# A change to a kernel

A Trainium2 kernel in raw Bass for eight cores. Each change is traced through the code before it is run; then its result is given, and at the end why.

## The inputs

From the reference program:

~~~python
kernel_name = 'mk_seq_postln_d1_jaxref_1024_752de4'
def setup_inputs(seed: int = 0):
    np.random.seed(seed)
    _w = jnp.asarray
    def _L0_attn_setup():
        import jax, jax.numpy as jnp
        import numpy as np
        D_MODEL = 1024
        B, S = (4, 4096)
        def _linear_scan(x_scan, a):
            def combine(l, r):
                al, xl = l
                ar, xr = r
                return (al * ar, ar * xl + xr)
            _, h = jax.lax.associative_scan(combine, (a, x_scan), axis=1)
            return h
        key = jax.random.key(seed)
        ks = jax.random.split(key, 4)
        scale = 1.0 / np.sqrt(D_MODEL)
        return {'x': jax.random.normal(ks[0], (B, S, D_MODEL), dtype=jnp.float32), 'Wg': jax.random.normal(ks[1], (D_MODEL, D_MODEL), dtype=jnp.float32) * scale, 'bg': jnp.zeros((D_MODEL,), dtype=jnp.float32), 'Wv': jax.random.normal(ks[2], (D_MODEL, D_MODEL), dtype=jnp.float32) * scale, 'bv': jnp.zeros((D_MODEL,), dtype=jnp.float32), 'Wd': jax.random.normal(ks[3], (D_MODEL, D_MODEL), dtype=jnp.float32) * scale, 'bd': jnp.ones((D_MODEL,), dtype=jnp.float32)}
    _L0_attn_in = _L0_attn_setup()
    def _L0_ffn_setup():
        import jax, jax.numpy as jnp
        import numpy as np
        DIM = 1024
        def _reference_tuple_inner(x, W_r, W_k, W_v, mu_r, mu_k):
            B, T, C = x.shape
            x_prev = jnp.concatenate([jnp.zeros((B, 1, C), x.dtype), x[:, :-1, :]], axis=1)
            xr = mu_r * x + (1.0 - mu_r) * x_prev
            xk = mu_k * x + (1.0 - mu_k) * x_prev
            r = jax.nn.sigmoid(jnp.einsum('btc,dc->btd', xr, W_r))
            k = jnp.einsum('btc,dc->btd', xk, W_k)
            k_act = jnp.square(jax.nn.relu(k))
            out = r * jnp.einsum('btc,dc->btd', k_act, W_v)
            new_state = x[:, -1, :]
            return (out, new_state)
        key = jax.random.key(seed)
        ks = jax.random.split(key, 6)
        B, T, C = (8, 2048, DIM)
        x = jax.random.normal(ks[0], (B, T, C), dtype=jnp.float32)
        s = 1.0 / np.sqrt(C)
        W_r = jax.random.uniform(ks[1], (C, C), jnp.float32, -s, s)
        W_k = jax.random.uniform(ks[2], (C, C), jnp.float32, -s, s)
        W_v = jax.random.uniform(ks[3], (C, C), jnp.float32, -s, s)
        mu_r = jax.random.uniform(ks[4], (C,), jnp.float32)
        mu_k = jax.random.uniform(ks[5], (C,), jnp.float32)
        return {'x': x, 'W_r': W_r, 'W_k': W_k, 'W_v': W_v, 'mu_r': mu_r, 'mu_k': mu_k}
    _L0_ffn_in = _L0_ffn_setup()
    _d = {
        "L0_attn_x": _L0_attn_in["x"],
        "L0_attn_Wg": _L0_attn_in["Wg"],
        "L0_attn_bg": _L0_attn_in["bg"],
        "L0_attn_Wv": _L0_attn_in["Wv"],
        "L0_attn_bv": _L0_attn_in["bv"],
        "L0_attn_Wd": _L0_attn_in["Wd"],
        "L0_attn_bd": _L0_attn_in["bd"],
        "L0_ffn_W_r": _L0_ffn_in["W_r"],
        "L0_ffn_W_k": _L0_ffn_in["W_k"],
        "L0_ffn_W_v": _L0_ffn_in["W_v"],
        "L0_ffn_mu_r": _L0_ffn_in["mu_r"],
        "L0_ffn_mu_k": _L0_ffn_in["mu_k"],
    }
    _x0 = _d["L0_attn_x"]
    _d["L0_attn_x"] = jax.random.normal(jax.random.fold_in(jax.random.key(seed), 1), (8, 4096, 1024), dtype=_x0.dtype)
    del _x0
    return _d
~~~

## The kernel

This version passes the check below.

~~~python
import contextlib
import numpy as np
import concourse.bass as bass
import concourse.mybir as mybir
from concourse.bass_utils import run_bass_kernel_spmd
F32 = mybir.dt.float32
BF16 = mybir.dt.bfloat16
AF = mybir.ActivationFunctionType
ALU = mybir.AluOpType
D = 1024
NB = 8
T = 8
N = 512
SEQ = T * N
EPS = 1e-5
UNITS = [(t, k) for k in range(NB) for t in (0, 1)] + [(t, k) for t in range(2, T) for k in range(NB)]
UIDX = {tk: u for u, tk in enumerate(UNITS)}
NU = len(UNITS)
NSLOT = NU + NB * T
END = NSLOT + 7
STAT_AT = {0: 17, 1: 22, 2: 27}
STAT_AT.update({t: 8 * t + 9 for t in range(3, T)})
STAT_AT.update({T + t: NU + 8 * t + 9 for t in range(T)})
Q_STATS = {s: q for q, s in STAT_AT.items()}
Q_FIRST = {s + 1: q for q, s in STAT_AT.items()}
Q_SECOND = {s + 2: q for q, s in STAT_AT.items()}
Q_THIRD = {s + 3: q for q, s in STAT_AT.items()}
Q_FOURTH = {s + 4: q for q, s in STAT_AT.items()}
SUM_AT = {}
SQ_AT = {}
for t in range(T):
    for k in range(4):
        free = {1: 18, 2: 23}.get(t, 0)
        SUM_AT.setdefault(max(free, UIDX[(t, 4 + k)] + 1), []).append((t, k))
        SQ_AT.setdefault(max(free, UIDX[(t, 2 * k + 1)] + 2), []).append((t, k))
        SUM_AT.setdefault(NU + 8 * t + 8, []).append((T + t, k))
        SQ_AT.setdefault(NU + 8 * t + (7, 8, 9, 9)[k], []).append((T + t, k))
MIX_AT = {}
for k in range(NB):
    MIX_AT.setdefault(NU - 8 + k, []).append((0, k))
for t in range(1, T):
    for k in range(NB):
        MIX_AT.setdefault(NU + 8 * (t - 1) + min(k, 6), []).append((t, k))
ZUSE = {0: (0, 1), 1: (1, 1), 2: (2, 1), 3: (0, 2), 4: (1, 2), 5: (0, 3), 6: (1, 3), 7: (0, 4)}
def build_nc():
    nc = bass.Bass("TRN2", target_bir_lowering=False)
    xt = nc.dram_tensor("xt", [T, 128, NB * N], F32, kind="ExternalInput").ap()
    wg_d = nc.dram_tensor("wg", [128, 8192], F32, kind="ExternalInput").ap()
    wv_d = nc.dram_tensor("wv", [128, 8192], F32, kind="ExternalInput").ap()
    wd_d = nc.dram_tensor("wd", [128, 8192], F32, kind="ExternalInput").ap()
    wr_d = nc.dram_tensor("wr", [128, 8192], F32, kind="ExternalInput").ap()
    wk_d = nc.dram_tensor("wk", [128, 8192], F32, kind="ExternalInput").ap()
    wo_d = nc.dram_tensor("wvf", [128, 8192], F32, kind="ExternalInput").ap()
    bpk_d = nc.dram_tensor("bpk", [128, 40], F32, kind="ExternalInput").ap()
    yt = nc.dram_tensor("yt", [T, 128, NB * N], F32, kind="ExternalOutput").ap()
    y1d = nc.dram_tensor("y1d", [128, NB * SEQ], F32, kind="Internal").ap()
    y1d3 = y1d.rearrange("p (k n) -> p k n", k=NB)
    es = contextlib.ExitStack()
    with es:
        def sb(name, shape, dt, stack=es):
            return stack.enter_context(nc.sbuf_tensor(name, shape, dt))
        wrb = sb("wrb", [128, 8192], BF16)
        wkb = sb("wkb", [128, 8192], BF16)
        wob = sb("wob", [128, 8192], BF16)
        z0 = sb("z0", [128, NB * (N + 1)], F32)
        z1 = sb("z1", [128, NB * (N + 1)], F32)
        xbf = [sb("xbf0", [128, NB * N], BF16), sb("xbf1", [128, NB * N], BF16)]
        xra = sb("xra", [128, NB * N], BF16)
        y1a = sb("y1a", [128, NB * (N + 1)], F32)
        dif = sb("dif", [128, 2 * N], F32)
        zs = sb("zs", [128, 4 * N], BF16)
        zq = sb("zq", [128, NB * N], BF16)
        var = sb("var", [128, N], F32)
        bpk = sb("bpk_s", [128, 40], F32)
        ones = sb("ones", [128, 128], BF16)
        carry = sb("carry", [128, NB], F32)
        eps = sb("eps", [128, 1], F32)
        part_a = contextlib.ExitStack()
        wgb = sb("wgb", [128, 8192], BF16, part_a)
        wvb = sb("wvb", [128, 8192], BF16, part_a)
        wdb = sb("wdb", [128, 8192], BF16, part_a)
        xres = sb("xres", [128, 4 * N], F32, part_a)
        sg = sb("sg", [128, 3 * N], F32, part_a)
        aa = sb("aa", [128, 3 * N], F32, part_a)
        part_a.close()
        rb = [sb("r0", [128, NB * N], F32), sb("r1", [128, NB * N], F32)]
        kab = [sb("kab0", [128, NB * N], BF16), sb("kab1", [128, NB * N], BF16)]
        xrb = sb("xrb", [128, NB * N], BF16)
        rl = sb("rl", [128, 2 * N], F32)
        bank = [es.enter_context(nc.psum_tensor(f"b{i}", [128, N], F32)) for i in range(6)]
        psm = es.enter_context(nc.psum_tensor("psm", [128, N], F32))
        psq = es.enter_context(nc.psum_tensor("psq", [128, N], F32))
        def sem(name):
            return es.enter_context(nc.semaphore(name))
        s_const, s_bpk = sem("const"), sem("bpk_in")
        s_wa = [sem(f"wa{k}") for k in range(NB)]
        s_wr, s_wk, s_wo = sem("wr_in"), sem("wk_in"), sem("wo_in")
        s_xbf = [sem(f"xbf{i}_in") for i in range(3)]
        s_xres = [sem(f"xres{i}_in") for i in range(4)]
        s_st = [[sem(f"z{i}_out{h}") for h in range(2)] for i in range(3)]
        s_y1 = [sem(f"y1_{k}_in") for k in range(NB)]
        s_yo = [[sem(f"y{i}_out{h}") for h in range(2)] for i in range(2)]
        s_trio, s_grp, s_stat = sem("trio"), sem("grp"), sem("stat")
        s_sg, s_tv, s_sd = sem("sg_done"), sem("tv_done"), sem("sd_done")
        s_msq, s_rs, s_zq = sem("msq"), sem("rs"), sem("zq_done")
        s_rl, s_kab, s_r = sem("rl_done"), sem("kab_done"), sem("r_done")
        s_xs, s_scan, s_var, s_sub, s_app = sem("xs"), sem("scan"), sem("var_done"), sem("sub"), sem("app")
        s_dif, s_mix, s_om = sem("dif_done"), sem("mix"), sem("om")
        s_aff, s_car, s_z, s_zs, s_res = sem("aff"), sem("car"), sem("z_add"), sem("zs_done"), sem("res_add")
        block = es.enter_context(nc.Block())
        zx = wkb[:, :].bitcast(F32)
        y1buf = [y1a, z1]
        xk = [xbf[0], xbf[1]]
        xr = [xra, xrb]
        xin = [xbf[0], xbf[1], xra]
        def blk(t, k):
            return t[:, k * N:(k + 1) * N]
        def ring(t, i, n):
            return t[:, (i % n) * N:(i % n + 1) * N]
        def zcols(q, lo, hi):
            if q >= T:
                return rb[(q - T) % 2][:, lo * N:hi * N]
            if ZUSE[q][0] == 2:
                return zx[:, lo * N:hi * N]
            return (z0, z1)[ZUSE[q][0]][:, lo * N:hi * N]
        def z3(q, h):
            return zcols(q, 4 * h, 4 * h + 4).rearrange("p (k n) -> p k n", k=4)
        def y1now(t, k):
            return y1buf[t % 2][:, k * (N + 1) + 1:(k + 1) * (N + 1)]
        def y1prev(t, k):
            return y1buf[t % 2][:, k * (N + 1):k * (N + 1) + N]
        mean4 = bass.AP(psm, 0, [[N, 128], [0, 4], [1, N]])
        rstd4 = bass.AP(psq, 0, [[N, 128], [0, 4], [1, N]])
        def wt(w, k, kc):
            return w[:, (k * 8 + kc) * 128:(k * 8 + kc + 1) * 128]
        @block.sync
        def _(sp):
            sp.dma_start(out=bpk[:, :], in_=bpk_d).then_inc(s_bpk, 16)
            def load_res(u):
                t, k = UNITS[u]
                if u >= 4:
                    sp.wait_ge(s_z, u - 3)
                sp.dma_start(out=ring(xres, u, 4), in_=xt[t][:, k * N:(k + 1) * N]).then_inc(s_xres[u % 4], 16)
            def load_y1(t, k):
                b, n = ZUSE[t]
                sp.wait_ge(s_st[b][k // 4], 16 * n)
                if t == 0:
                    sp.wait_ge(s_const, 4)
                    sp.dma_start(out=y1now(0, k), in_=y1d3[:, k, 0:N]).then_inc(s_y1[k], 16)
                    return
                b, n = ZUSE[t - 1]
                sp.wait_ge(s_st[b][k // 4], 16 * n)
                if t == 1:
                    sp.wait_ge(s_st[1][0], 16 * ZUSE[6][1])
                    sp.wait_ge(s_st[1][1], 16 * ZUSE[6][1])
                else:
                    sp.wait_ge(s_res, 8 * (t - 2) + k + 1)
                sp.dma_start(out=y1buf[t % 2][:, k * (N + 1):(k + 1) * (N + 1)],
                             in_=y1d3[:, k, t * N - 1:(t + 1) * N]).then_inc(s_y1[k], 16)
            def store(q, h):
                sp.wait_ge(s_app, 2 * q + h + 1)
                if q < T:
                    sp.dma_start(out=y1d3[:, 4 * h:4 * h + 4, q * N:(q + 1) * N],
                                 in_=z3(q, h)).then_inc(s_st[ZUSE[q][0]][h], 16)
                else:
                    sp.dma_start(out=yt[q - T][:, 4 * h * N:(4 * h + 4) * N],
                                 in_=zcols(q, 4 * h, 4 * h + 4)).then_inc(s_yo[(q - T) % 2][h], 16)
            for u in range(3):
                load_res(u)
            for s in range(END):
                if s + 3 < NU:
                    load_res(s + 3)
                if s in Q_THIRD:
                    store(Q_THIRD[s], 0)
                if s in Q_FOURTH:
                    store(Q_FOURTH[s], 1)
                if s == 40:
                    for k in range(NB):
                        load_y1(0, k)
                if s == NU - 1:
                    for k in range(NB):
                        load_y1(1, k)
                if s >= NU and (s - NU) // 8 + 1 < T:
                    t, j = (s - NU) // 8 + 1, (s - NU) % 8
                    if t >= 2:
                        for k in ((0, 1, 2), (3, 4), (5, 6, 7))[j] if j < 3 else ():
                            load_y1(t, k)
            for i in range(2):
                for h in range(2):
                    sp.wait_ge(s_yo[i][h], 16 * (T // 2))
        @block.gpsimd
        def _(g):
            g.memset(ones[:, :], 1.0 / D).then_inc(s_const, 1)
            g.memset(carry[:, :], 0.0).then_inc(s_const, 1)
            g.memset(eps[:, :], EPS).then_inc(s_const, 1)
            g.memset(bass.AP(y1a, 0, [[NB * (N + 1), 128], [N + 1, NB]]), 0.0).then_inc(s_const, 1)
            def load_x(t, h):
                if t >= 3:
                    last = UIDX[(t - 3, NB - 1)]
                    g.wait_ge(s_trio, 3 * last + 3)
                g.dma_start(out=xin[t % 3][:, 4 * h * N:(4 * h + 4) * N],
                            in_=xt[t][:, 4 * h * N:(4 * h + 4) * N]).then_inc(s_xbf[t % 3], 16)
            def load_wa(k):
                cols = slice(k * 1024, (k + 1) * 1024)
                g.dma_start(out=wgb[:, cols], in_=wg_d[:, cols]).then_inc(s_wa[k], 16)
                g.dma_start(out=wvb[:, cols], in_=wv_d[:, cols]).then_inc(s_wa[k], 16)
                g.dma_start(out=wdb[:, cols], in_=wd_d[:, cols]).then_inc(s_wa[k], 16)
            load_x(0, 0)
            load_x(0, 1)
            load_wa(0)
            load_x(1, 0)
            load_x(1, 1)
            for k in range(1, NB):
                load_wa(k)
                if k == 4:
                    load_x(2, 0)
                    load_x(2, 1)
            def affine(u):
                g.wait_ge(s_sd, u + 1)
                g.tensor_scalar(out=ring(aa, u, 3), in0=ring(aa, u, 3), scalar1=0.998, scalar2=0.001,
                                op0=ALU.mult, op1=ALU.add).then_inc(s_aff, 1)
            def z_add(u):
                t, k = UNITS[u]
                g.wait_ge(s_scan, u + 1)
                zb = zcols(t, k, k + 1)
                g.tensor_copy(out=carry[:, k:k + 1], in_=zb[:, N - 1:N]).then_inc(s_car, 1)
                g.wait_ge(s_car, u + 1)
                g.wait_ge(s_xres[u % 4], 16 * (u // 4 + 1))
                g.tensor_tensor(out=zb, in0=zb, in1=ring(xres, u, 4), op=ALU.add).then_inc(s_z, 1)
            def pair_sum(q, k):
                if q < T:
                    g.wait_ge(s_z, UIDX[(q, 4 + k)] + 1)
                else:
                    g.wait_ge(s_res, 8 * (q - T) + 4 + k + 1)
                if q >= 1:
                    g.wait_ge(s_stat, q)
                g.tensor_tensor(out=blk(zs, k), in0=zcols(q, k, k + 1), in1=zcols(q, 4 + k, 5 + k),
                                op=ALU.add).then_inc(s_zs, 1)
            def res_add(t, k):
                g.wait_ge(s_om, 8 * t + k + 1)
                zb = blk(rb[t % 2], k)
                g.tensor_tensor(out=zb, in0=zb, in1=y1now(t, k), op=ALU.add).then_inc(s_res, 1)
            for s in range(END):
                if s < NU:
                    affine(s)
                if 1 <= s <= NU:
                    z_add(s - 1)
                if NU < s <= NSLOT:
                    t, j = (s - 1 - NU) // 8, (s - 1 - NU) % 8
                    for i in range(3 * j, 3 * j + 3):
                        if i >= 16:
                            res_add(t, i - 16)
                for q, k in SUM_AT.get(s, ()):
                    pair_sum(q, k)
                if s in (16, 17, 25, 33, 41):
                    t = {16: 3, 17: 4, 25: 5, 33: 6, 41: 7}[s]
                    load_x(t, 0)
                    load_x(t, 1)
                if s == 19:
                    for c in range(4):
                        cols = slice(c * 2048, (c + 1) * 2048)
                        g.dma_start(out=wrb[:, cols], in_=wr_d[:, cols]).then_inc(s_wr, 16)
                if s == 21:
                    for c in range(4):
                        cols = slice(c * 2048, (c + 1) * 2048)
                        g.dma_start(out=wob[:, cols], in_=wo_d[:, cols]).then_inc(s_wo, 16)
                if s == 35:
                    g.wait_ge(s_st[2][0], 16)
                    g.wait_ge(s_st[2][1], 16)
                    for c in range(4):
                        cols = slice(c * 2048, (c + 1) * 2048)
                        g.dma_start(out=wkb[:, cols], in_=wk_d[:, cols]).then_inc(s_wk, 16)
        @block.scalar
        def _(a):
            a.wait_ge(s_bpk, 16)
            a.wait_ge(s_const, 4)
            def evac(u):
                t, k = UNITS[u]
                b = 3 * (u % 2)
                if u >= 3:
                    a.wait_ge(s_scan, u - 2)
                a.wait_ge(s_trio, 3 * u + 1)
                a.activation(out=ring(sg, u, 3), in_=bank[b][:, :], func=AF.Sigmoid,
                             bias=bpk[:, k:k + 1]).then_inc(s_sg, 1)
                a.wait_ge(s_trio, 3 * u + 2)
                a.activation(out=bank[b + 1][:, :], in_=bank[b + 1][:, :], func=AF.Tanh,
                             bias=bpk[:, 8 + k:9 + k]).then_inc(s_tv, 1)
                a.wait_ge(s_trio, 3 * u + 3)
                a.activation(out=ring(aa, u, 3), in_=bank[b + 2][:, :], func=AF.Sigmoid,
                             bias=bpk[:, 16 + k:17 + k]).then_inc(s_sd, 1)
            def square(q, p):
                if q < T:
                    a.wait_ge(s_z, UIDX[(q, 2 * p + 1)] + 1)
                else:
                    a.wait_ge(s_res, 8 * (q - T) + 2 * p + 2)
                if q >= 1:
                    a.wait_ge(s_stat, q)
                a.activation(out=zq[:, 2 * p * N:(2 * p + 2) * N], in_=zcols(q, 2 * p, 2 * p + 2),
                             func=AF.Square).then_inc(s_zq, 1)
            def square_mean(q):
                a.wait_ge(s_stat, q + 1)
                a.activation(out=var[:, :], in_=psm[:, :], func=AF.Square).then_inc(s_msq, 1)
            def rstd(q):
                a.wait_ge(s_var, q + 1)
                a.activation(out=var[:, :], in_=var[:, :], func=AF.Ln, bias=eps[:, 0:1]).then_inc(s_msq, 1)
                a.wait_ge(s_msq, 2 * q + 2)
                a.activation(out=psq[:, :], in_=var[:, :], func=AF.Exp, scale=-0.5).then_inc(s_rs, 1)
            def relu(n):
                t, k = n // 8, n % 8
                gidx = 24 * t + k
                a.wait_ge(s_grp, gidx + 1)
                if n >= 2:
                    a.wait_ge(s_kab, n - 1)
                a.activation(out=ring(rl, n, 2), in_=bank[gidx % 6][:, :], func=AF.Relu).then_inc(s_rl, 1)
            def relu_square(n):
                t, k = n // 8, n % 8
                a.wait_ge(s_rl, n + 1)
                if t >= 2:
                    a.wait_ge(s_grp, 24 * (t - 2) + 24)
                a.activation(out=blk(kab[t % 2], k), in_=ring(rl, n, 2), func=AF.Square).then_inc(s_kab, 1)
            def gate(n):
                t, k = n // 8, n % 8
                gidx = 24 * t + 8 + k
                a.wait_ge(s_grp, gidx + 1)
                if t >= 2:
                    a.wait_ge(s_yo[t % 2][k // 4], 16 * (t // 2))
                a.activation(out=blk(rb[t % 2], k), in_=bank[gidx % 6][:, :], func=AF.Sigmoid).then_inc(s_r, 1)
            for s in range(END):
                if s in Q_FIRST:
                    square_mean(Q_FIRST[s])
                if s < NU:
                    evac(s)
                elif s < NSLOT:
                    t, j = (s - NU) // 8, (s - NU) % 8
                    for i in range(3 * j, 3 * j + 3):
                        if i < 8:
                            relu(8 * t + i)
                            if i >= 1:
                                relu_square(8 * t + i - 1)
                        elif i < 16:
                            if i == 8:
                                relu_square(8 * t + 7)
                            gate(8 * t + i - 8)
                for q, p in SQ_AT.get(s, ()):
                    square(q, p)
                if s in Q_FIRST:
                    rstd(Q_FIRST[s])
        @block.vector
        def _(v):
            v.wait_ge(s_bpk, 16)
            v.wait_ge(s_const, 4)
            def product(u):
                b = 3 * (u % 2)
                v.wait_ge(s_sg, u + 1)
                v.wait_ge(s_tv, u + 1)
                v.tensor_tensor(out=ring(sg, u, 3), in0=ring(sg, u, 3), in1=bank[b + 1][:, :],
                                op=ALU.mult).then_inc(s_xs, 1)
            def scan(u):
                t, k = UNITS[u]
                v.wait_ge(s_aff, u + 1)
                v.wait_ge(s_xs, u + 1)
                if t >= 1:
                    v.wait_ge(s_car, UIDX[(t - 1, k)] + 1)
                b, n = ZUSE[t]
                if n >= 2:
                    v.wait_ge(s_st[b][k // 4], 16 * (n - 1))
                v.tensor_tensor_scan(out=zcols(t, k, k + 1), data0=ring(aa, u, 3), data1=ring(sg, u, 3),
                                     initial=carry[:, k:k + 1], op0=ALU.mult, op1=ALU.add).then_inc(s_scan, 1)
            def variance(q):
                v.wait_ge(s_msq, 2 * q + 1)
                v.tensor_tensor(out=var[:, :], in0=psq[:, :], in1=var[:, :],
                                op=ALU.subtract).then_inc(s_var, 1)
            def centre(q, h):
                v.wait_ge(s_zs, 4 * q + 4)
                v.wait_ge(s_zq, 4 * q + 4)
                v.tensor_tensor(out=z3(q, h), in0=z3(q, h), in1=mean4, op=ALU.subtract).then_inc(s_sub, 1)
            def scale(q, h):
                v.wait_ge(s_rs, q + 1)
                v.wait_ge(s_sub, 2 * q + h + 1)
                v.tensor_tensor(out=z3(q, h), in0=z3(q, h), in1=rstd4, op=ALU.mult).then_inc(s_app, 1)
            def mix(t, k):
                n = 8 * t + k
                v.wait_ge(s_y1[k], 16 * (t + 1))
                v.tensor_tensor(out=ring(dif, n, 2), in0=y1now(t, k), in1=y1prev(t, k),
                                op=ALU.subtract).then_inc(s_dif, 1)
                v.wait_ge(s_dif, n + 1)
                if t < 2:
                    v.wait_ge(s_trio, 3 * UIDX[(6 + t, NB - 1)] + 3)
                else:
                    v.wait_ge(s_grp, 24 * (t - 2) + 8)
                v.scalar_tensor_tensor(out=blk(xk[t % 2], k), in0=ring(dif, n, 2), scalar=bpk[:, 32 + k:33 + k],
                                       in1=y1prev(t, k), op0=ALU.mult, op1=ALU.add).then_inc(s_mix, 1)
                if t == 1:
                    v.wait_ge(s_z, NU)
                elif t >= 2:
                    v.wait_ge(s_grp, 24 * (t - 2) + 16)
                v.scalar_tensor_tensor(out=blk(xr[t % 2], k), in0=ring(dif, n, 2), scalar=bpk[:, 24 + k:25 + k],
                                       in1=y1prev(t, k), op0=ALU.mult, op1=ALU.add).then_inc(s_mix, 1)
            def gated(t, k):
                gidx = 24 * t + 16 + k
                v.wait_ge(s_r, 8 * t + k + 1)
                v.wait_ge(s_grp, gidx + 1)
                zb = blk(rb[t % 2], k)
                v.tensor_tensor(out=zb, in0=zb, in1=bank[gidx % 6][:, :], op=ALU.mult).then_inc(s_om, 1)
            for s in range(END):
                if s in Q_FIRST:
                    variance(Q_FIRST[s])
                if s < NU:
                    product(s)
                    scan(s)
                elif s < NSLOT:
                    t, j = (s - NU) // 8, (s - NU) % 8
                    for i in range(3 * j, 3 * j + 3):
                        if i >= 16:
                            gated(t, i - 16)
                if s in Q_FIRST:
                    centre(Q_FIRST[s], 0)
                if s in Q_SECOND:
                    centre(Q_SECOND[s], 1)
                if s in Q_THIRD:
                    scale(Q_THIRD[s], 0)
                if s in Q_FOURTH:
                    scale(Q_FOURTH[s], 1)
                for t, k in MIX_AT.get(s, ()):
                    mix(t, k)
        @block.tensor
        def _(p):
            p.wait_ge(s_const, 4)
            def trio(u):
                t, k = UNITS[u]
                b = 3 * (u % 2)
                p.wait_ge(s_wa[k], 48)
                p.wait_ge(s_xbf[t % 3], 32 * (t // 3 + 1))
                for gi, (w, freed) in enumerate(((wgb, s_sg), (wvb, s_xs), (wdb, s_sd))):
                    if u >= 2:
                        p.wait_ge(freed, u - 1)
                    for kc in range(NB):
                        mm = p.matmul(out=bank[b + gi][:, :], lhsT=wt(w, k, kc), rhs=blk(xin[t % 3], kc),
                                      start=(kc == 0), stop=(kc == NB - 1))
                    mm.then_inc(s_trio, 1)
            def group(t, i):
                gidx = 24 * t + i
                kind, k = i // 8, i % 8
                old = gidx - 6
                if old < 0:
                    u = NU - 2 + gidx // 3
                    p.wait_ge((s_sg, s_xs, s_sd)[gidx % 3], u + 1)
                else:
                    p.wait_ge((s_rl, s_r, s_om)[old % 24 // 8], 8 * (old // 24) + old % 8 + 1)
                w = (wkb, wrb, wob)[kind]
                rhs = (xk[t % 2], xr[t % 2], kab[t % 2])[kind]
                if t == 0 and k == 0:
                    p.wait_ge((s_wk, s_wr, s_wo)[kind], 64)
                for kc in range(NB):
                    if kind == 0 and k == 0:
                        p.wait_ge(s_mix, 16 * t + 2 * kc + 1)
                    if kind == 1 and k == 0:
                        p.wait_ge(s_mix, 16 * t + 2 * kc + 2)
                    if kind == 2 and k == 0:
                        p.wait_ge(s_kab, 8 * t + kc + 1)
                    mm = p.matmul(out=bank[gidx % 6][:, :], lhsT=wt(w, k, kc), rhs=blk(rhs, kc),
                                  start=(kc == 0), stop=(kc == NB - 1))
                mm.then_inc(s_grp, 1)
            def stats(q):
                if q >= 1:
                    p.wait_ge(s_app, 2 * q)
                for k in range(4):
                    p.wait_ge(s_zs, 4 * q + k + 1)
                    p.matmul(out=psm[:, :], lhsT=ones[:, :], rhs=blk(zs, k), start=(k == 0), stop=(k == 3))
                for k in range(NB):
                    p.wait_ge(s_zq, 4 * q + k // 2 + 1)
                    mm = p.matmul(out=psq[:, :], lhsT=ones[:, :], rhs=blk(zq, k), start=(k == 0), stop=(k == NB - 1))
                mm.then_inc(s_stat, 1)
            for s in range(END):
                if s < NU:
                    trio(s)
                elif s < NSLOT:
                    t, j = (s - NU) // 8, (s - NU) % 8
                    for i in range(3 * j, 3 * j + 3):
                        group(t, i)
                if s in Q_STATS:
                    stats(Q_STATS[s])
    return nc
def slab_lin(w):
    return np.ascontiguousarray(
        np.asarray(w, np.float32).reshape(8, 128, 8, 128)
        .transpose(1, 2, 0, 3).reshape(128, 8192))
def kernel(L0_attn_x, L0_attn_Wg, L0_attn_bg, L0_attn_Wv, L0_attn_bv, L0_attn_Wd,
           L0_attn_bd, L0_ffn_W_r, L0_ffn_W_k, L0_ffn_W_v, L0_ffn_mu_r, L0_ffn_mu_k):
    x = np.asarray(L0_attn_x, dtype=np.float32)
    B = x.shape[0]
    packs = [np.asarray(a, np.float32).reshape(NB, 128).T
             for a in (L0_attn_bg, L0_attn_bv, L0_attn_bd, L0_ffn_mu_r, L0_ffn_mu_k)]
    bpk = np.ascontiguousarray(np.concatenate(packs, axis=1))
    shared = {
        "wg": slab_lin(L0_attn_Wg),
        "wv": slab_lin(L0_attn_Wv),
        "wd": slab_lin(L0_attn_Wd),
        "wr": slab_lin(np.asarray(L0_ffn_W_r, np.float32).T),
        "wk": slab_lin(np.asarray(L0_ffn_W_k, np.float32).T),
        "wvf": slab_lin(np.asarray(L0_ffn_W_v, np.float32).T),
        "bpk": bpk,
    }
    nc = build_nc()
    in_maps = []
    for b in range(B):
        m = dict(shared)
        m["xt"] = np.ascontiguousarray(
            x[b].reshape(T, N, NB, 128).transpose(0, 3, 2, 1)).reshape(T, 128, NB * N)
        in_maps.append(m)
    res = run_bass_kernel_spmd(nc, in_maps, core_ids=list(range(B)))
    out = np.empty((B, SEQ, D), dtype=np.float32)
    for b in range(B):
        out[b] = np.asarray(res.results[b]["yt"]).reshape(T, 128, NB, N).transpose(0, 3, 2, 1).reshape(SEQ, D)
    return out
~~~

## The check

Each version is built for the chip and then run in the instruction-level simulator with its race detector on. The run must end, and the outputs must be finite and agree with the reference within bounds. A version can fail by a data race, a semaphore race, a deadlock, NaN or inf, wrong values, a read of memory that it has not written, or a refusal by the build. The simulator fills memory that was never written with NaN and refuses most reads of bytes that still belong to an earlier tile. The race detector takes semaphore waits and drains, with what follows from them, as order. Queue order serves between TensorE's matmuls and transposes, except in the row-tile case below; on another engine it does not order a compute instruction's write after an earlier compute instruction's read, whatever the distance. It also counts as data races, when nothing orders them, two engines on one PSUM bank and 32-partition quadrant, reads included; two matmuls from different row tiles of one tiling mode into one bank and quadrant; and two Pool instructions in which different Q7 cores both read or both write the same 16 partitions, the cores being counted from each operand's start partition. A wait on an engine's compute instruction covers its earlier compute instructions. Most reads of SBUF or PSUM bytes last written under another tensor's name are refused, padding included.

## Change 1, to the kernel above

~~~diff
--- before.py
+++ after.py
@@ -18,9 +18,10 @@
 NU = len(UNITS)
 NSLOT = NU + NB * T
 END = NSLOT + 7
-STAT_AT = {0: 17, 1: 22, 2: 27}
-STAT_AT.update({t: 8 * t + 9 for t in range(3, T)})
-STAT_AT.update({T + t: NU + 8 * t + 9 for t in range(T)})
+STAT_AT = {0: 17, 1: 23, 2: 29, 3: 35}
+STAT_AT.update({t: 8 * t + 9 for t in range(4, T)})
+STAT_AT.update({T + t: NU + 8 * t + 10 for t in range(T - 1)})
+STAT_AT[2 * T - 1] = NSLOT + 1
 Q_STATS = {s: q for q, s in STAT_AT.items()}
 Q_FIRST = {s + 1: q for q, s in STAT_AT.items()}
 Q_SECOND = {s + 2: q for q, s in STAT_AT.items()}
@@ -30,17 +31,15 @@
 SQ_AT = {}
 for t in range(T):
     for k in range(4):
-        free = {1: 18, 2: 23}.get(t, 0)
+        free = STAT_AT[t - 1] + 1 if t else 0
         SUM_AT.setdefault(max(free, UIDX[(t, 4 + k)] + 1), []).append((t, k))
         SQ_AT.setdefault(max(free, UIDX[(t, 2 * k + 1)] + 2), []).append((t, k))
         SUM_AT.setdefault(NU + 8 * t + 8, []).append((T + t, k))
         SQ_AT.setdefault(NU + 8 * t + (7, 8, 9, 9)[k], []).append((T + t, k))
 MIX_AT = {}
-for k in range(NB):
-    MIX_AT.setdefault(NU - 8 + k, []).append((0, k))
 for t in range(1, T):
     for k in range(NB):
-        MIX_AT.setdefault(NU + 8 * (t - 1) + min(k, 6), []).append((t, k))
+        MIX_AT.setdefault(NU + 8 * (t - 1) + (0, 1, 1, 2, 3, 4, 5, 5)[k], []).append((t, k))
 ZUSE = {0: (0, 1), 1: (1, 1), 2: (2, 1), 3: (0, 2), 4: (1, 2), 5: (0, 3), 6: (1, 3), 7: (0, 4)}
 def build_nc():
     nc = bass.Bass("TRN2", target_bir_lowering=False)
@@ -105,13 +104,13 @@
         s_msq, s_rs, s_zq = sem("msq"), sem("rs"), sem("zq_done")
         s_rl, s_kab, s_r = sem("rl_done"), sem("kab_done"), sem("r_done")
         s_xs, s_scan, s_var, s_sub, s_app = sem("xs"), sem("scan"), sem("var_done"), sem("sub"), sem("app")
-        s_dif, s_mix, s_om = sem("dif_done"), sem("mix"), sem("om")
+        s_dif, s_xk, s_xr, s_om = sem("dif_done"), sem("xk_mix"), sem("xr_mix"), sem("om")
         s_aff, s_car, s_z, s_zs, s_res = sem("aff"), sem("car"), sem("z_add"), sem("zs_done"), sem("res_add")
         block = es.enter_context(nc.Block())
         zx = wkb[:, :].bitcast(F32)
         y1buf = [y1a, z1]
-        xk = [xbf[0], xbf[1]]
-        xr = [xra, xrb]
+        xk = [xra, xbf[1]]
+        xr = [xbf[0], xrb]
         xin = [xbf[0], xbf[1], xra]
         def blk(t, k):
             return t[:, k * N:(k + 1) * N]
@@ -180,10 +179,10 @@
                 if s == NU - 1:
                     for k in range(NB):
                         load_y1(1, k)
-                if s >= NU and (s - NU) // 8 + 1 < T:
-                    t, j = (s - NU) // 8 + 1, (s - NU) % 8
-                    if t >= 2:
-                        for k in ((0, 1, 2), (3, 4), (5, 6, 7))[j] if j < 3 else ():
+                if s >= NU + 7:
+                    t, j = (s - NU - 7) // 8 + 2, (s - NU - 7) % 8
+                    if t < T and j < 3:
+                        for k in ((0, 1), (2, 3, 4), (5, 6, 7))[j]:
                             load_y1(t, k)
             for i in range(2):
                 for h in range(2):
@@ -311,6 +310,8 @@
                 a.wait_ge(s_grp, gidx + 1)
                 if n >= 2:
                     a.wait_ge(s_kab, n - 1)
+                else:
+                    a.wait_ge(s_scan, NU)
                 a.activation(out=ring(rl, n, 2), in_=bank[gidx % 6][:, :], func=AF.Relu).then_inc(s_rl, 1)
             def relu_square(n):
                 t, k = n // 8, n % 8
@@ -378,24 +379,27 @@
                 v.wait_ge(s_rs, q + 1)
                 v.wait_ge(s_sub, 2 * q + h + 1)
                 v.tensor_tensor(out=z3(q, h), in0=z3(q, h), in1=rstd4, op=ALU.mult).then_inc(s_app, 1)
-            def mix(t, k):
-                n = 8 * t + k
+            def difference(t, k, n):
                 v.wait_ge(s_y1[k], 16 * (t + 1))
                 v.tensor_tensor(out=ring(dif, n, 2), in0=y1now(t, k), in1=y1prev(t, k),
                                 op=ALU.subtract).then_inc(s_dif, 1)
                 v.wait_ge(s_dif, n + 1)
+            def mix_k(t, k, n):
                 if t < 2:
-                    v.wait_ge(s_trio, 3 * UIDX[(6 + t, NB - 1)] + 3)
+                    v.wait_ge(s_trio, 3 * UIDX[((5, 7)[t], NB - 1)] + 3)
                 else:
                     v.wait_ge(s_grp, 24 * (t - 2) + 8)
                 v.scalar_tensor_tensor(out=blk(xk[t % 2], k), in0=ring(dif, n, 2), scalar=bpk[:, 32 + k:33 + k],
-                                       in1=y1prev(t, k), op0=ALU.mult, op1=ALU.add).then_inc(s_mix, 1)
-                if t == 1:
+                                       in1=y1prev(t, k), op0=ALU.mult, op1=ALU.add).then_inc(s_xk, 1)
+            def mix_r(t, k, n):
+                if t == 0:
+                    v.wait_ge(s_trio, 3 * UIDX[(6, NB - 1)] + 3)
+                elif t == 1:
                     v.wait_ge(s_z, NU)
-                elif t >= 2:
+                else:
                     v.wait_ge(s_grp, 24 * (t - 2) + 16)
                 v.scalar_tensor_tensor(out=blk(xr[t % 2], k), in0=ring(dif, n, 2), scalar=bpk[:, 24 + k:25 + k],
-                                       in1=y1prev(t, k), op0=ALU.mult, op1=ALU.add).then_inc(s_mix, 1)
+                                       in1=y1prev(t, k), op0=ALU.mult, op1=ALU.add).then_inc(s_xr, 1)
             def gated(t, k):
                 gidx = 24 * t + 16 + k
                 v.wait_ge(s_r, 8 * t + k + 1)
@@ -421,8 +425,19 @@
                     scale(Q_THIRD[s], 0)
                 if s in Q_FOURTH:
                     scale(Q_FOURTH[s], 1)
+                if NU - 15 <= s < NU - 7:
+                    k = s - NU + 15
+                    difference(0, k, k)
+                    mix_k(0, k, k)
+                if NU - 7 <= s < NU + 1:
+                    k = s - NU + 7
+                    difference(0, k, 8 + k)
+                    mix_r(0, k, 8 + k)
                 for t, k in MIX_AT.get(s, ()):
-                    mix(t, k)
+                    n = 8 * t + 8 + k
+                    difference(t, k, n)
+                    mix_k(t, k, n)
+                    mix_r(t, k, n)
         @block.tensor
         def _(p):
             p.wait_ge(s_const, 4)
@@ -453,9 +468,9 @@
                     p.wait_ge((s_wk, s_wr, s_wo)[kind], 64)
                 for kc in range(NB):
                     if kind == 0 and k == 0:
-                        p.wait_ge(s_mix, 16 * t + 2 * kc + 1)
+                        p.wait_ge(s_xk, 8 * t + kc + 1)
                     if kind == 1 and k == 0:
-                        p.wait_ge(s_mix, 16 * t + 2 * kc + 2)
+                        p.wait_ge(s_xr, 8 * t + kc + 1)
                     if kind == 2 and k == 0:
                         p.wait_ge(s_kab, 8 * t + kc + 1)
                     mm = p.matmul(out=bank[gidx % 6][:, :], lhsT=wt(w, k, kc), rhs=blk(rhs, kc),
~~~

### Trace

1. The hunks, in order:
   - `STAT_AT`: attention stats move to slots 17, 23, 29, 35, 41, 49, 57, 65. FFN stats move to 74, 82, ..., 122, and 129.
   - `free` now follows `STAT_AT[t-1]+1`. `MIX_AT` loses t=0 and uses offsets (0,1,1,2,3,4,5,5).
   - `s_mix` is split into `s_xk` and `s_xr`.
   - `xk[0]` becomes `xra` and `xr[0]` becomes `xbf[0]`.
   - SP's y1 loads for t>=2 start at slot 71.
   - `relu` gains `a.wait_ge(s_scan, NU)` for n<2.
   - `mix` splits into `difference`, `mix_k` and `mix_r`. Tile 0 runs in two passes, slots 49-56 and 57-64.
   - `group` waits on the new semaphores.

2. Constants: NU=64, NSLOT=128, END=135. The stats slots are all distinct and at least 6 apart. `stats(q)` waits `s_app >= 2q`, whose last increment is in vector slot STAT+4, always before the next stats slot. For q=15, `scale` runs in slots 132 and 133 and the stores in the same slots, all below 135. Tensor reaches slot 129 because the `Q_STATS` test is outside the `elif`. The tail is complete.

3. Does any square or sum come after its stats, or out of q order?
   - q=1: free is 18, so all are at 18.
   - q=2: free is 24. Sums are at 24, after z_add(23) in that same Pool slot; squares are at 24,24,24,25; stats at 29.
   - q=3: free is 30. Sums are at 30,30,31,32, squares at 30,30,31,33, stats at 35.
   - q=4: free is 36, squares at 36,37,39,41, stats at 41. From tensor's slot 41, Scalar's slot 41 needs only trio(41), which tensor issues before the stats.
   - q=7: sums at 61-64, squares ending at 65, stats at 65.
   - q=8: squares at 71-73, sums at 72, stats at 74.
   - q=15: squares at 127-129, sums at 128, stats at 129.

   Each `s_stat >= q` wait refers to an earlier tensor slot, and the counts stay monotone.

4. Can the later stats starve reuse of a z buffer? scan(5,0) at slot 40 waits for `s_st[0][0] >= 32`, the store of q=3, which SP issues at 38; half 1 is stored at 39 and needed at 44. q=1 is stored at 26,27 for scan slot 32. q=4 is stored at 44,45 for slot 48, and q=5 at 52,53 for slot 56. The wkb refill is the tight one. Pool slot 35 waits for q=2's stores at SP 32,33; SP slot 33 needs `s_z >= 33`, met at Pool slot 33, and scale(2,1) at vector 33 stands behind scan(33), whose affine is already issued, and itself waits for rstd(2) at scalar 30 and centre(2,1) at vector 31. No cycle forms.

5. The new buffer assignment: `xin[t%3]` gives xra its last attention tile at t=5, xbf0 at t=6, xbf1 at t=7. `mix_k` waits for trio of (5,7), unit 47, or (7,7), unit 63. `mix_r` at t=0 waits for (6,7), unit 55. `mix_k(0,0)` runs at slot 49 and `mix_r(0,0)` at 57, after those trios are due. The last fills of xra and xbf0 were awaited by the trios that read them. From t=2, the waits for `24*(t-2)+8` and `+16` cover kinds 0 and 1, the readers of xk and xr. Every overwrite has its readers finished.

6. Counts: `s_xk` rises by 8 per tile, in k order, and `s_xr` likewise: mix_r(0,7) in slot 64 comes before the `MIX_AT` loop of that slot. Thus `8*t+kc+1` names the right write. Tensor slot 64 needs xk(0), done by vector slot 56; group(0,8) at tensor 66 needs xr(0,7) from vector 64. For t=1 the mixes end at slot 69, ahead of group(1,0) at 72.

7. The `dif` ring: n runs 0..7, 8..15, then 8t+8+k, starting at 16. Does difference(n) overwrite a slot that mix n-2 may still be reading on the same queue? The wait `s_dif, n+1` inside difference(n-1) is a wait for value n on an instruction issued after the mixes of n-2, so it covers their reads. Slot 64 emits n=15 then n=16, with no gap. The read-after-write is covered by the wait within each call, which the Trainium skill's VectorE page requires even on one engine.

8. The old group(0,0) waited for mix(0,7), issued in vector slot 63 after the last scan. That order is gone, since xk(0,7) is now from slot 56. What depended on it? The overlay is r0 on wgb (16384 B), r1 on wvb, kab0 and kab1 on wdb, xrb on xres (8192 B), and rl (4096 B) on sg's ring slots 0 and 1. sg is read by `product` and `scan` on VectorE.
   - rl: `relu(0)` and `relu(1)` wait `s_scan >= 64`, covering every vector access to sg. Later relus follow through `s_kab`.
   - r0, r1, kab: the weights are read only by TensorE, and `s_grp` increments on later matmuls.
   - xrb: `s_z >= 64` at t=1 covers the xres reads.

   The lost order is replaced in the one place it mattered.

9. y1 loads: load_y1(2,k) goes out at SP 71 (k=0,1), 72 (2-4), 73 (5-7). It waits `s_res >= k+1`, and res_add(0,0..1) is in Pool 70, 0,2..4 in 71, 0,5..7 in 72. mix(2,0) is at vector 72, mix(2,1..2) at 73, mix(2,5) at 76, mix(2,6..7) at 77. The chain for mix(2,2) is vector 70 gated, Pool 71, SP 72, vector 73, which always moves forward. The last tile loads at 111-113 and mixes at 112-117; t=8 is excluded.

10. Do these loads overwrite y1 data still to be read? `s_res` implies `s_om`, and gated(t,k) is issued after every mix of tile t (tile 0 ends at 64, gated starts at 69; tile 1 ends at 69, gated starts at 77). The res_add read itself is awaited. load_y1(1) into z1 waits for both stores of q=6, SP 60 and 61.

11. Semaphore question: the second tile-0 pass waits again for `s_y1[k] >= 16` while load_y1(1,k) may add to it. The first pass waited for that value by slot 56. load_y1(1,k) is behind q=6's scale at slots 60,61, so load 0 is known complete before load 1 starts. Only the first load can meet the value. Later loads of one k follow the mix that awaited their predecessor.

12. SP stores and loads: store(8,0) at SP 77 waits for scale(8,0) in vector 77, which needs stats(8) in tensor 74 and rstd in scalar 75. gate(2,0) in scalar 82 needs that store, and gate(2,4) at 84 needs store(8,1) at 78. All go forward.

13. Weighing: no fault was found in order, counts, overlays or progress. The riskiest new access is relu(0)'s write into rl over sg, after the early xk pass; it is closed by `a.wait_ge(s_scan, NU)`. The in-place reuse of xra at slot 49 is closed by the trio wait for (5,7). The arithmetic is unchanged, so values should match. The forecast is a pass.

Verdict before the run: it passes the check (chance of passing: 91 in 100).

### Result

The version passed the check. It also gave the right result on a Trainium2 chip.

## Why change 1 passed

A near version read memory that it had not written, or went out of bounds:

~~~text
RuntimeError: Attempt to read data for sbuf tensor sg (id: 27) accessed memory that's potentially conflicting with
  - rl (line 60, 
~~~

From that version to this one:

~~~diff
--- before.py
+++ after.py
@@ -311,4 +311,6 @@
                 if n >= 2:
                     a.wait_ge(s_kab, n - 1)
+                else:
+                    a.wait_ge(s_scan, NU)
                 a.activation(out=ring(rl, n, 2), in_=bank[gidx % 6][:, :], func=AF.Relu).then_inc(s_rl, 1)
             def relu_square(n):
~~~

The place most easily broken is the storage of `rl`. After `part_a.close()` it takes the first 4096 bytes of `sg`, ring slots 0 and 1. Unit 63 uses slot 63 % 3 = 0, the slot that `relu(0)` writes.

In the kernel before the change, `group(0, 0)` waited at kc=7 for `s_mix` >= 15. `mix(0, 7)` stands in vector slot 63 behind `scan(63)`, so `relu(0)`, behind `s_grp`, came after the last reads of `sg`. Now `mix_k(0, 7)` stands in slot 56. `group(0, 0)` needs `s_xk` up to 8 and `s_sg` >= 63, neither of which covers `product(63)` or `scan(63)`. The added `a.wait_ge(s_scan, NU)` restores the order: `scan(63)` is the last reader of `sg`. Later relus follow it on the scalar queue.

The near version differs in exactly those two lines, and its message names a read of `sg` conflicting with `rl`. The reader is likely `product(63)` or `scan(63)`; the printed part does not name the instruction. The rule comes from the check and the message: most reads of bytes last written under another tensor's name are refused. On a chip the missing wait could let `relu(0)` overwrite data still to be read (not run). The version with the wait passed the check and gave the right result on the chip.

The trace in hindsight. Step 8 decided it: it asked what had depended on the wait for `mix(0, 7)`, listed the overlays with their sizes, and closed `rl` over `sg` with `s_scan >= 64`. Step 13 named the same access as the riskiest. The stats slots, square and sum slots, y1 load slots, mix slots and `dif` numbering recount as written. The pass agrees with the reasoning on buffer reuse, the `s_y1` counts and progress in steps 4 to 12; the chip result is separate support for the values. No step rested on left-out lines.

To carry over. When a change moves a producer earlier in its queue, list what its consumers' waits had also ordered, above all the first write into storage that overlays a closed group of buffers, and find the wait that now covers the last reader there.
